# A change to a kernel

A Trainium2 kernel in raw Bass. Each change is traced through the code before it is run; then its result is given, and at the end why.

## The inputs

From the reference program:

~~~python
kernel_name = 'mk_flamingo_gated_d1_seqx_r8_32d50c'
~~~

The reference program's inputs, by name, type and shape:

~~~text
x: float32 [8, 256, 128]
ctx_1024: float32 [8, 256, 128]
g_xattn: float32 [1]
g_ffn: float32 [1]
L0_ffn_Wqkv: float32 [6, 128, 3072]
L0_ffn_q_scale: float32 [6, 64]
L0_ffn_k_scale: float32 [6, 64]
L0_ffn_Wo: float32 [6, 1024, 128]
L0_ffn_ln_g: float32 [6, 128]
L0_ffn_ln_b: float32 [6, 128]
L0_ffn_W1: float32 [6, 128, 682]
L0_ffn_b1: float32 [6, 682]
L0_ffn_W2: float32 [6, 341, 128]
L0_ffn_b2: float32 [6, 128]
~~~

## The kernel

This version passes the check below. Parts that the changes do not touch are left out, as marked.

~~~python
from contextlib import ExitStack
import concourse.bass as bass
from concourse import mybir
F32 = mybir.dt.float32
BF16 = mybir.dt.bfloat16
ALU = mybir.AluOpType
ACT = mybir.ActivationFunctionType
AX_X = mybir.AxisListType.X
P = 128
NB = 8
SEQ = 256
TILES = SEQ // P
D = 128
DEPTH = 6
HEADS = 16
DH = 64
HALF = DH // 2
WIN = 32
NWT = P // WIN
INNER = HEADS * DH
BLK = INNER // P
FF = int(D * 4 * 2 / 3)
FC = [(0, 128), (128, 128), (256, FF - 256)]
ONE = FF - 256
CH = 512
HPC = CH // DH
# ... lines 27 to 37 stand in the diff
                    c_cos, c_sin, c_mask, c_ident, c_shift, c_carry, out):
    x_v = x.rearrange("b (t p) d -> p (b t) d", p=P)
    ctx_v = ctx.rearrange("b (t p) d -> p (b t) d", p=P)
    out_v = out.rearrange("b (t p) d -> p (b t) d", p=P)
    with ExitStack() as es:
        def sb(name, shape, dtype=F32):
            return es.enter_context(nc.sbuf_tensor(name, shape, dtype))
        def bank(name, shape):
            return es.enter_context(nc.psum_tensor(name, shape, F32))
        def sem(name):
            return es.enter_context(nc.semaphore(name))
        Wqkv = sb("Wqkv", [P, 2, 3 * INNER])
        Wo = sb("Wo", [P, 2, BLK, D])
# ... lines 51 to 53 left out
        G = sb("G", [P, DEPTH])
        Bt = sb("Bt", [P, DEPTH])
        TA = sb("TA", [P, DEPTH, TILES * 2 * DH])
        TB = sb("TB", [P, DEPTH, TILES * 2 * DH])
        mask = sb("mask", [P, TILES, 2 * WIN])
        maskb = sb("maskb", [P, TILES, 2 * WIN], BF16)
# ... lines 60 to 62 left out
        carry = sb("carry", [P, P])
        negh = sb("negh", [P, NB * TILES])
        gates = sb("gates", [P, 2])
# ... lines 66 to 72 stand in the diff
        RN = sb("RN", [P, TILES, 2, HEADS])
        T1 = sb("T1", [P, T1S, CH])
        T2 = sb("T2", [P, T2S, CH])
        QT = sb("QT", [P, BLK, SEQ])
        KT = sb("KT", [P, BLK, WIN + SEQ])
        V = sb("V", [P, 2, TILES, INNER])
        PB = sb("PB", [P, TILES, HEADS, 2 * WIN])
        NMX = sb("NMX", [P, TILES, HEADS])
# ... lines 81 to 87 stand in the diff
        XN = sb("XN", [P, TILES, D])
        XNT = sb("XNT", [P, SEQ])
        BS = sb("BS", [P, TILES, 6])
        MV = sb("MV", [P, TILES, 2])
        RV = sb("RV", [P, TILES])
        NMR = sb("NMR", [P, TILES])
        G1 = sb("G1", [P, 2, SEQ])
        U = sb("U", [P, len(FC), SEQ])
        pt = PT[:, :, :, :, :].rearrange("p t a i q -> p (t a i q)")
        BSa = pt[:, 0:NB * TILES * 6].rearrange("p (i n) -> p i n", n=6)
        MVa = pt[:, 128:128 + NB * TILES * 2].rearrange("p (i n) -> p i n", n=2)
        RVa = pt[:, 192:192 + NB * TILES]
        cosc = pt[:, 256:256 + TILES * 2 * DH]
        sinc = pt[:, 512:512 + TILES * 2 * DH]
        CTX = T2[:, 0:4, :].rearrange("p a n -> p (a n)").rearrange("p (k d) -> p k d", d=D)
# ... lines 103 to 105 left out
        XCT = [OTS[:, 2 * i:2 * i + 2, :].rearrange("p a n -> p (a n)") for i in range(2)]
        Us = [OTS[:, 4 + 2 * i:6 + 2 * i, :].rearrange("p a n -> p (a n)") for i in range(2)]
        Gs = [PB[:, i, 0:HPC, :].rearrange("p h n -> p (h n)") for i in range(2)]
        KB = [bank(f"KB{i}", [P, CH]) for i in range(2)]
# ... lines 110 to 115 stand in the diff
        M0t = M0[:, 0:TILES * D].rearrange("p (t d) -> p t d", t=TILES)
        x_in = sem("x_in")
        ctx_in = sem("ctx_in")
# ... lines 119 to 125 left out
        zeroed = sem("zeroed")
# ... lines 127 to 139 left out
        f_o = sem("f_o")
        f_x1 = sem("f_x1")
        bf_done = sem("bf_done")
        xt_mm = sem("xt_mm")
        yt_ready = sem("yt_ready")
        chunk_mm = sem("chunk_mm")
        v_evac = sem("v_evac")
        sq_done = sem("sq_done")
        rope_done = sem("rope_done")
        sq_summed = sem("sq_summed")
        added = sem("added")
        ss_clamped = sem("ss_clamped")
        norms = sem("norms")
        rn_ready = sem("rn_ready")
        qk_ready = sem("qk_ready")
        tq_mm = sem("tq_mm")
        tq_evac = sem("tq_evac")
        ot_mm = sem("ot_mm")
        ot_evac = sem("ot_evac")
        sims_mm = sem("sims_mm")
        s_max = sem("s_max")
        s_shifted = sem("s_shifted")
        p_exp = sem("p_exp")
        p_sum = sem("p_sum")
# ... lines 164 to 170 stand in the diff
        xs_hi = sem("xs_hi")
        xs_lo = sem("xs_lo")
        bn_done = sem("bn_done")
# ... lines 174 to 195 left out
        def layer(n):
            return n // NB
        def after(eng, s, count):
            if count > 0:
                eng.wait_ge(s, count)
# ... lines 201 to 203 left out
        def live(n):
            return 0 <= n < NBL
        def either(eng, *users):
            for n, s, count in users:
                if live(n):
                    eng.wait_ge(s, count)
                    return
        block = es.enter_context(nc.Block())
        @block.sync
        def _(sp):
            sp.dma_start(X1[:, :, :], x_v).then_inc(x_in, 16)
            sp.dma_start(CTX, ctx_v).then_inc(ctx_in, 16)
            for l in range(DEPTH):
                sp.dma_start(QS[:, l, 0:DH], wide(q_scale[l:l + 1, :], 0, P)).then_inc(scale_in, 16)
                sp.dma_start(QS[:, l, DH:2 * DH], wide(k_scale[l:l + 1, :], 0, P)).then_inc(scale_in, 16)
            sp.dma_start(ident[:, :], c_ident).then_inc(const_in, 16)
            sp.dma_start(shift[:, :], c_shift).then_inc(const_in, 16)
            sp.dma_start(carry[:, :], c_carry).then_inc(const_in, 16)
            sp.dma_start(cosc, c_cos).then_inc(const_in, 16)
            sp.dma_start(sinc, c_sin).then_inc(const_in, 16)
            sp.dma_start(mask[:, :, :].rearrange("p t n -> p (t n)"), c_mask).then_inc(const_in, 16)
            sp.dma_start(gates[:, 0:1], wide(g_xattn.rearrange("(a n) -> a n", a=1), 0, P)).then_inc(const_in, 16)
            sp.dma_start(gates[:, 1:2], wide(g_ffn.rearrange("(a n) -> a n", a=1), 0, P)).then_inc(const_in, 16)
            sp.dma_start(G[:, :], ln_g).then_inc(small_in, 16)
            sp.dma_start(Bt[:, :], ln_b).then_inc(small_in, 16)
            sp.dma_start(B1[:, :, :, :].rearrange("p l h c -> p (l h c)"), b1).then_inc(small_in, 16)
            def load_qkv(l, third):
                cols = slice(third * INNER, (third + 1) * INNER)
                sp.dma_start(Wqkv[:, l % 2, cols], wqkv[l, :, cols]).then_inc(wqkv_in, 16)
            def load_wo(l):
                sp.dma_start(Wo[:, l % 2, :, :], wo[l, :, :].rearrange("(k p) d -> p k d", p=P)).then_inc(wo_in, 16)
            def load_ffn(l):
                sp.dma_start(W1[:, l % 2, :], w1[l, :, :]).then_inc(ffn_in, 16)
                for c, (f0, fn) in enumerate(FC):
                    sp.dma_start(W2[0:fn, l % 2, c, :], w2[l, f0:f0 + fn, :]).then_inc(ffn_in, 16)
                sp.dma_start(W2[ONE:ONE + 1, l % 2, 2, :], b2[l:l + 1, :]).then_inc(ffn_in, 16)
            for l in range(2):
                for third in range(3):
                    load_qkv(l, third)
                load_wo(l)
                load_ffn(l)
                if l == 0:
# ... lines 246 to 268 stand in the diff
                        sp.wait_ge(wqkv_in, 16 * 3 * l)
                        sp.wait_ge(chunk_mm, 12 * NB * (l - 1))
                        load_qkv(l, m % NB - 1)
                    elif m % NB == 4:
                        sp.wait_ge(wo_in, 16 * l)
                        sp.wait_ge(pj_mm, NB * (l - 1))
                        load_wo(l)
                    elif m % NB == 5:
                        sp.wait_ge(ffn_in, 16 * 5 * l)
                        sp.wait_ge(po_mm, NB * (l - 1))
                        load_ffn(l)
            for i, (t0, t1) in enumerate(PARTS):
                sp.wait_ge(o_ready, i + 1)
                sp.dma_start(out_v[:, t0:t1, :], Y[:, t0:t1, :]).then_inc(out_done, 16)
            sp.wait_ge(out_done, 16 * len(PARTS))
        @block.tensor
        def _(pe):
            mm, tr = pe.matmul, pe.transpose
            def first(n, odd, a, b, c):
                if b:
# ... lines 289 to 291 left out
                    for f in range(TILES):
                        last = mm(FP[1 - odd][:, f * SEQ:(f + 1) * SEQ], xct[:, SEQ + f * P:SEQ + (f + 1) * P],
                                  xct[:, 0:SEQ], start=True, stop=True)
                    last.then_inc(f_h, 1)
                if c:
                    pe.wait_ge(f_u, n - 1)
                    after(pe, f_x1, n - 2)
                    for t in range(TILES):
                        for f in range(TILES):
                            last = mm(KB[odd][:, t * D:(t + 1) * D],
                                      Us[odd][:, f * SEQ + t * P:f * SEQ + (t + 1) * P], CTs[odd][:, f, :],
                                      start=(f == 0), stop=(f == TILES - 1))
                    last.then_inc(f_o, 1)
                if a:
                    pe.wait_ge(f_xn, n + 1)
                    pe.wait_ge(f_cts, n + 1)
                    after(pe, f_ev, n - 1)
                    for t in range(TILES):
                        tr(TQ[odd][:, t * P:(t + 1) * P], XNs[odd][:, t, :], ident[:, :])
                        last = tr(TQ[odd][:, SEQ + t * P:SEQ + (t + 1) * P], CTs[odd][:, t, :], ident[:, :])
                    last.then_inc(f_tr, 1)
            pe.wait_ge(const_in, 16 * 8)
            pipeline(first, NB, 2)
            pe.wait_ge(f_x1, NB)
# ... lines 316 to 354 stand in the diff
                pe.wait_ge(y_ready, n + 1)
                after(pe, u_done, 3 * (n - 3))
                for t in range(TILES):
                    last = tr(M1[:, t * P:(t + 1) * P], Y[:, (n % NB) * TILES + t, :], ident[:, :])
                last.then_inc(xt_mm, 1)
            def qkv(n, i):
                if not live(n):
                    return
                t, c = CHUNKS[i]
                if i == 0:
                    pe.wait_ge(yt_ready, n + 1)
                    pe.wait_ge(wqkv_in, 16 * 3 * (layer(n) + 1))
# ... lines 367 to 405 stand in the diff
                for blk in range(BLK):
                    for w in range(NWT):
                        for a in range(2):
                            rows = slice(DH * a, DH * a + DH)
                            c = t * P + w * WIN
# ... lines 411 to 446 stand in the diff
                    for blk in range(BLK):
                        last = mm(M0t[:, t, :], OTS[:, blk, t * P:(t + 1) * P], Wo[:, layer(m) % 2, blk, :],
                                  start=(blk == 0), stop=(blk == BLK - 1))
                last.then_inc(pj_mm, 1)
            def shifted(q):
                if not live(q):
                    return
                either(pe, (q + 3, yt_ready, q + 4), (q - 1, u_done, 3 * q))
                pe.wait_ge(yc_ready, q + 1)
                fx = M1[:, 0:TILES * HALF * 2].rearrange("p (t d) -> p t d", t=TILES)
                mm(fx, shift[:, :], YC[:, q % 2, :, D // 2:D], start=True, stop=False, skip_group_check=True)
                mm(fx[:, 1, :], carry[:, :], YC[:, q % 2, 0, D // 2:D], start=False, stop=True,
                   skip_group_check=True).then_inc(fx_mm, 1)
            def turn_xn(q):
# ... lines 461 to 463 left out
                for t in range(TILES):
                    last = tr(M1[:, t * P:(t + 1) * P], XN[:, t, :], ident[:, :])
                last.then_inc(ft_mm, 1)
            def ffn_in_mm(q, c):
                if not live(q):
                    return
                f0, fn = FC[c]
                if c == 0:
                    pe.wait_ge(xnt_ready, q + 1)
                    pe.wait_ge(ffn_in, 16 * 5 * (layer(q) + 1))
                elif c == 1:
                    pe.wait_ge(y_ready, NB + q)
                else:
                    pe.wait_ge(u_done, 3 * q + 1)
                for half in range(2):
                    last = mm(HB[c][0:fn, half * SEQ:(half + 1) * SEQ],
                              W1[:, layer(q) % 2, half * FF + f0:half * FF + f0 + fn], XNT[:, :],
                              start=True, stop=True)
                last.then_inc(h_mm, 1)
            def ffn_out_mm(q):
                if not live(q):
                    return
                pe.wait_ge(u_done, 3 * q + 3)
                if live(q + 1):
                    pe.wait_ge(yc_ready, q + 2)
                for t in range(TILES):
                    for k in range(len(FC)):
                        rows = P if k < 2 else ONE + 1
                        last = mm(M0t[:, t, :], U[0:rows, k, t * P:(t + 1) * P], W2[0:rows, layer(q) % 2, k, :],
                                  start=(k == 0), stop=(k == len(FC) - 1))
                last.then_inc(po_mm, 1)
# ... lines 495 to 497 left out
        def _(act):
# ... lines 499 to 501 left out
            f(maskb[:, :, :], mask[:, :, :], ACT.Copy).then_inc(bf_done, 1)
            f(identb[:, :], ident[:, :], ACT.Copy).then_inc(bf_done, 1)
            act.wait_ge(ctx_in, 16)
            def first(n, odd, a, b, c):
                if b:
                    act.wait_ge(f_h, n)
                    f(Gs[1 - odd], FP[1 - odd], ACT.Gelu).then_inc(f_gelu, 1)
                if a:
                    after(act, f_o, n - 1)
                    f(CTs[odd][:, :, :], CTX[:, batch(n), :], ACT.Copy).then_inc(f_cts, 1)
                    act.wait_ge(f_tr, n + 1)
# ... lines 513 to 560 stand in the diff
                act.wait_ge(ss_clamped, m + 1)
                f(RC[:, :, :, :], RC[:, :, :, :], ACT.Sqrt).then_inc(norms, 1)
            def low_half(q):
                if not live(q):
                    return
                act.wait_ge(yc_ready, q + 1)
                f(XS[:, :, 0:D // 2], YC[:, q % 2, :, 0:D // 2], ACT.Copy).then_inc(xs_lo, 1)
            def high_half(q):
                if not live(q):
                    return
                act.wait_ge(fx_mm, q + 1)
                f(XS[:, :, D // 2:D], M1[:, 0:TILES * D // 2].rearrange("p (t d) -> p t d", t=TILES),
                  ACT.Copy).then_inc(xs_hi, 1)
            def normalize_xs(q):
                if not live(q):
                    return
                act.wait_ge(rv_done, q + 1)
                act.wait_ge(nmr_done, q + 1)
                for t in range(TILES):
                    last = f(XN[:, t, :], XS[:, t, :], ACT.Identity, bias=NMR[:, t:t + 1], scale=RV[:, t:t + 1])
                last.then_inc(xn_ready, 1)
            def evac_xn(q):
                if not live(q):
                    return
                act.wait_ge(ft_mm, q + 1)
                act.wait_ge(small_in, 16 * 3)
                f(XNT[:, :], M1[:, 0:SEQ], ACT.Identity, bias=Bt[:, layer(q):layer(q) + 1],
                  scale=G[:, layer(q):layer(q) + 1]).then_inc(xnt_ready, 1)
            def gelu(q, k):
                if not live(q):
                    return
                fn = FC[k][1]
# ... lines 593 to 611 stand in the diff
                act.wait_ge(s_shifted, 2 * m + t + 1)
                f(PB[:, t, :, :], PB[:, t, :, :], ACT.Exp).then_inc(p_exp, 1)
            def evac_v(n, i):
                if not live(n):
                    return
# ... lines 617 to 636 stand in the diff
                for t in range(TILES):
                    i = (n % NB) * TILES + t
                    last = dve.bn_stats(BSa[:, i, :], X1[:, i, :])
                last.then_inc(f_stats, 1)
            def means(k):
                dve.wait_ge(f_stats, (k + 1) * NB)
                for i in range(NB * TILES):
                    last = dve.bn_aggr(MVa[:, i, :], BSa[:, i, :])
                last.then_inc(f_mv, 1)
            def normalize(to, i):
                return ts(to, X1[:, i, :], MVa[:, i, 0:1], RVa[:, i:i + 1],
                          ALU.subtract, ALU.mult)
            def first(n, odd, a, b, c):
                if a:
                    after(dve, f_tr, n - 1)
                    for t in range(TILES):
                        last = normalize(XNs[odd][:, t, :], (n % NB) * TILES + t)
                    last.then_inc(f_xn, 1)
                if b:
                    dve.wait_ge(f_gelu, n)
                    after(dve, f_o, n - 2)
                    tt(Us[1 - odd], FP[1 - odd], Gs[1 - odd], ALU.mult).then_inc(f_u, 1)
                if c:
                    dve.wait_ge(f_o, n - 1)
                    stt(out=X1[:, batch(n - 2), :], in0=KB[odd][:, 0:TILES * D].rearrange("p (t d) -> p t d", t=TILES),
                        scalar=tg[:, 0:1], in1=X1[:, batch(n - 2), :], op0=ALU.mult, op1=ALU.add).then_inc(f_x1, 1)
# ... lines 663 to 671 left out
            for l in range(DEPTH):
                for t in range(TILES):
                    cols = slice(t * 2 * DH, (t + 1) * 2 * DH)
                    tt(TA[:, l, cols], cosc[:, cols], QS[:, l, :], ALU.mult)
                    last = tt(TB[:, l, cols].rearrange("p (c s d) -> p c s d", c=2, s=2),
                              sinc[:, cols].rearrange("p (c s d) -> p c s d", c=2, s=2),
                              qs[:, l, :, ::-1, :], ALU.mult)
            last.then_inc(tab_done, 1)
            dve.wait_ge(f_rv, 1)
            dve.wait_ge(tanh_done, 1)
            pipeline(first, NB, 2)
            means(1)
            dve.wait_ge(f_rv, 2)
            for i in range(NB * TILES):
                last = normalize(Y[:, i, :], i)
                if i % TILES == TILES - 1:
# ... lines 688 to 726 stand in the diff
                if not live(m):
                    return
                dve.wait_ge(norms, m + 1)
                dve.reciprocal(RN[:, :, :, :], RC[:, :, :, :]).then_inc(rn_ready, 1)
            def add_heads(m):
                if not live(m):
                    return
                dve.wait_ge(pj_mm, m + 1)
                tt(YC[:, m % 2, :, :], M0t, Y[:, batch(m), :], ALU.add).then_inc(yc_ready, 1)
            def turned(m, t):
# ... lines 737 to 743 stand in the diff
                if not live(n):
                    return
                t, c = ROPES[i]
                h = c // 2
# ... lines 748 to 754 stand in the diff
                   wide(TA[:, layer(n):layer(n) + 1, tab], 1, HPC), ALU.mult)
                tt(T2[:, (8 * n + i) % T2S, :].rearrange("p (k s d) -> p k s d", k=HPC, s=2),
                   raw.rearrange("p (k s d) -> p k s d", k=HPC, s=2)[:, :, ::-1, :],
                   wide(TB[:, layer(n):layer(n) + 1, tab].rearrange("p a (s d) -> p a s d", s=2), 1, HPC),
                   ALU.mult).then_inc(rope_done, 1)
            def squares_sum(n, i):
                if not live(n):
                    return
                t, c = ROPES[i]
                dve.wait_ge(sq_done, 8 * n + i + 1)
                after(dve, ss_clamped, n)
                dve.tensor_reduce(SSQ[:, t, c // 2, (c % 2) * HPC:(c % 2 + 1) * HPC],
                                  SQ[:, i % SQS, :].rearrange("p (k d) -> p k d", k=HPC), AX_X, ALU.add
                                  ).then_inc(sq_summed, 1)
            def stats(q):
                if not live(q):
                    return
                dve.wait_ge(xs_hi, q + 1)
                dve.wait_ge(xs_lo, q + 1)
                for t in range(TILES):
                    last = dve.bn_stats(BS[:, t, :], XS[:, t, :])
                last.then_inc(bn_done, 1)
                dve.wait_ge(bn_done, q + 1)
                for t in range(TILES):
                    last = dve.bn_aggr(MV[:, t, :], BS[:, t, :])
                last.then_inc(mv_done, 1)
# ... lines 781 to 794 left out
            def sums(m, t):
                if not live(m):
                    return
                dve.wait_ge(p_exp, 2 * m + t + 1)
                dve.tensor_reduce(SS[:, t, :], PB[:, t, :, :], AX_X, ALU.add).then_inc(p_sum, 1)
            def inverse_sums(m, t):
                if not live(m):
                    return
                dve.wait_ge(p_sum, 2 * m + t + 1)
                dve.reciprocal(RS[:, t, :], SS[:, t, :]).then_inc(p_rsum, 1)
            def gated(q, k):
                if not live(q):
                    return
                fn = FC[k][1]
                dve.wait_ge(g_ready, 3 * q + k + 1)
                stt(out=U[0:fn, k, :], in0=HB[k][0:fn, 0:SEQ], scalar=B1[0:fn, layer(q), 0, k:k + 1],
                    in1=G1[0:fn, k % 2, :], op0=ALU.add, op1=ALU.mult).then_inc(u_done, 1)
            def add_ffn(q):
                if not live(q):
                    return
                dve.wait_ge(po_mm, q + 1)
                dve.wait_ge(yc_ready, q + 1)
                tt(Y[:, batch(q), :], M0t, YC[:, q % 2, :, :], ALU.add).then_inc(y_ready, 1)
            def finish(i):
                t0, t1 = PARTS[i]
                dve.wait_ge(y_ready, NBL + t1 // TILES)
                stt(out=Y[:, t0:t1, :], in0=Y[:, t0:t1, :], scalar=tg[:, 1:2], in1=X1[:, t0:t1, :],
                    op0=ALU.mult, op1=ALU.add).then_inc(o_ready, 1)
# ... lines 823 to 826 left out
        def _(pool):
            tt, ts = pool.tensor_tensor, pool.tensor_scalar
            pool.memset(negh[:, :], -0.5).then_inc(zeroed, 1)
            pool.wait_ge(zeroed, 4)
            def power(rv, mv, eps_done, k, done):
# ... lines 832 to 840 stand in the diff
            def step(n):
                scale(n - 1, 0)
# ... lines 843 to 864 stand in the diff
                pool.wait_ge(mv_done, q + 1)
                ts(NMR[:, :], MV[:, :, 0], -1.0, None, ALU.mult).then_inc(nm_done, 1)
                power(RV[:, :], MV[:, :, 1], var_eps, q, rv_done)
# ... lines 868 to 870 left out
            def norm(m, t):
                if not live(m):
                    return
                pool.wait_ge(p_rsum, 2 * m + t + 1)
                tt(PB[:, t, :, :], PB[:, t, :, :],
                   wide(RS[:, t, :].rearrange("p (h a) -> p h a", a=1), 2, 2 * WIN), ALU.mult).then_inc(p_ready, 1)
            def clamp(n):
                if not live(n):
                    return
                pool.wait_ge(sq_summed, 8 * n + 8)
                ts(RC[:, :, :, :], SSQ[:, :, :, :], 1e-24, None, ALU.max).then_inc(ss_clamped, 1)
            def add(n, i):
                if not live(n):
                    return
                pool.wait_ge(rope_done, 8 * n + i + 1)
                v = T1[:, (8 * n + i) % T1S, :]
                tt(v, v, T2[:, (8 * n + i) % T2S, :], ALU.add).then_inc(added, 1)
            def scale(m, i):
                if not live(m):
                    return
                t, c = ROPES[i]
                if i == 0:
                    pool.wait_ge(rn_ready, m + 1)
                pool.wait_ge(added, 8 * m + i + 1)
                v = T1[:, (8 * m + i) % T1S, :].rearrange("p (k d) -> p k d", k=HPC)
                r = RN[:, t, c // 2, (c % 2) * HPC:(c % 2 + 1) * HPC]
                tt(v, v, wide(r.rearrange("p (h a) -> p h a", a=1), 2, DH), ALU.mult).then_inc(qk_ready, 1)
# ... lines 898 to 901 left out
def constants():
    import numpy as np
    f = np.float32
    half = np.arange(0, DH, 2, dtype=f)
# ... lines 906 to 910 left out
    scale = (base[None, :] ** power[:, None]).astype(f)
# ... lines 912 to 937 left out
    for half in range(2):
# ... lines 939 to 953 left out
~~~

## The check

Each version is built for the chip and then run in the instruction-level simulator with its race detector on. The run must end, and the outputs must be finite and agree with the reference within bounds. A version can fail by a data race, a semaphore race, a deadlock, NaN or inf, wrong values, a read of memory that it has not written, or a refusal by the build. The simulator fills memory that was never written with NaN and refuses most reads of bytes that still belong to an earlier tile.

## Change 1, to the kernel above

~~~diff
--- before.py
+++ after.py
@@ -27,11 +27,11 @@
 NBL = NB * DEPTH
 EPS = 1e-5
 QK_SCALE = 8.0
-CHUNKS = [(0, 0), (0, 1), (0, 2), (0, 3), (1, 0), (0, 4), (0, 5), (1, 4), (1, 1), (1, 5), (1, 2), (1, 3)]
+CHUNKS = [(0, 0), (0, 1), (0, 2), (0, 3), (1, 0), (0, 4), (0, 5), (1, 1), (1, 4), (1, 2), (1, 3), (1, 5)]
+KBS = (0, 1, 0, 1, 0, 1, 1, 0, 1, 0, 1, 0)
 ROPES = [c for c in CHUNKS if c[1] < 4]
 T1S = 12
 T2S = 6
-TURNS = (0, 1, 0, 1, 0, 1, 1, 0)
 SQS = 4
 PARTS = [(0, 12), (12, 16)]
 def flamingo_kernel(nc, x, ctx, g_xattn, g_ffn, wqkv, q_scale, k_scale, wo, ln_g, ln_b, w1, b1, w2, b2,
@@ -66,7 +66,7 @@
         tg = sb("tg", [P, 2])
         X1 = sb("X1", [P, NB * TILES, D])
         Y = sb("Y", [P, NB * TILES, D])
-        YT = sb("YT", [P, SEQ])
+        YT = sb("YT", [P, 2, SEQ])
         SQ = sb("SQ", [P, SQS, CH])
         SSQ = sb("SSQ", [P, TILES, 2, HEADS])
         RC = sb("RC", [P, TILES, 2, HEADS])
@@ -81,7 +81,8 @@
         SS = sb("SS", [P, TILES, HEADS])
         RS = sb("RS", [P, TILES, HEADS])
         PT = sb("PT", [P, TILES, 2, HEADS, WIN])
-        BAND = [sb("BAND0", [P, NWT + 1, HEADS, WIN]), sb("BAND1", [P, NWT, HEADS, WIN])]
+        PW = sb("PW", [P, TILES, 2, HEADS, WIN])
+        VW = sb("VW", [P, TILES, INNER])
         OTS = sb("OTS", [P, BLK, SEQ])
         YC = sb("YC", [P, 2, TILES, D])
         XS = sb("XS", [P, TILES, D])
@@ -110,6 +111,7 @@
         TQ = [bank(f"TQ{i}", [P, CH]) for i in range(2)]
         SP = bank("SP", [P, 2, BLK, 2 * WIN])
         FP = [SP[:, i, :, :].rearrange("p k n -> p (k n)") for i in range(2)]
+        OB = FP
         M0 = bank("M0", [P, CH])
         M1 = bank("M1", [P, CH])
         HB = [M1, M0, M1]
@@ -164,7 +166,8 @@
         p_rsum = sem("p_rsum")
         p_ready = sem("p_ready")
         p_turned = sem("p_turned")
-        band_in = [sem("band_in0"), sem("band_in1")]
+        pw_in = [sem("pw_in0"), sem("pw_in1")]
+        vw_in = sem("vw_in")
         pj_mm = sem("pj_mm")
         yc_ready = sem("yc_ready")
         fx_mm = sem("fx_mm")
@@ -246,23 +249,32 @@
                     sp.wait_ge(wqkv_in, 16 * 3)
                     sp.wait_ge(wo_in, 16)
                     sp.wait_ge(ffn_in, 16 * 5)
-            def band(t, half, w, kt, v, column):
-                sp.dma_start(BAND[kt][WIN * v:WIN * v + WIN, column, :, :],
-                             PT[WIN * w:WIN * w + WIN, t, half, :, :]).then_inc(band_in[t], 16)
-            def bands(m, t):
+            def place(t, half, w, to, parity):
+                sp.dma_start(PW[WIN * to:WIN * to + WIN, t, parity, :, :],
+                             PT[WIN * w:WIN * w + WIN, t, half, :, :]).then_inc(pw_in[t], 16)
+            def places(m, t):
                 sp.wait_ge(p_turned, 2 * m + t + 1)
                 if t == 0:
-                    sp.wait_ge(zeroed, 5)
-                    after(sp, ot_mm, 4 * m)
-                else:
-                    band(1, 0, 0, 0, NWT - 1, NWT)
+                    after(sp, ot_mm, 2 * m)
                 for w in range(NWT):
-                    band(t, 1, w, t, w, w)
-                for w in range(1, NWT):
-                    band(t, 0, w, t, w - 1, w)
+                    place(t, 1, w, w, w % 2)
+                    place(t, 0, w, w + 1 if w % 2 == 0 else w - 1, w % 2)
+            def values(m):
+                if not live(m):
+                    return
+                sp.wait_ge(v_evac, 4 * m + 4)
+                sp.wait_ge(zeroed, 5)
+                after(sp, ot_mm, 2 * m)
+                for w in (0, 2):
+                    sp.dma_start(VW[WIN * w:WIN * w + WIN, :, :], V[WIN * w:WIN * w + WIN, m % 2, :, :]
+                                 ).then_inc(vw_in, 16)
+                sp.dma_start(VW[WIN * 3:WIN * 4, :, :], V[WIN:WIN * 2, m % 2, :, :]).then_inc(vw_in, 16)
+                sp.dma_start(VW[WIN:WIN * 2, 1, :], V[WIN * 3:WIN * 4, m % 2, 0, :]).then_inc(vw_in, 16)
+            values(0)
             for m in range(NBL):
-                bands(m, 0)
-                bands(m, 1)
+                places(m, 0)
+                places(m, 1)
+                values(m + 1)
                 l = m // NB + 1
                 if 2 <= l < DEPTH:
                     if 1 <= m % NB <= 3:
@@ -316,39 +328,37 @@
             pe.wait_ge(bf_done, 2)
             def step(n):
                 turn_y(n)
-                qkv(n - 1, 11)
-                project(n - 3)
+                turn(n - 1, 0)
                 qkv(n, 0)
+                turn(n - 1, 1)
                 qkv(n, 1)
-                shifted(n - 3)
-                ffn_out_mm(n - 4)
-                turn(n - 1, 0)
-                turn(n - 1, 1)
-                qkv(n, 2)
                 turn(n - 1, 2)
                 turn(n - 1, 3)
+                shifted(n - 3)
+                qkv(n, 2)
+                sims(n - 1, 0)
                 qkv(n, 3)
                 turn(n - 1, 4)
-                sims(n - 1, 0)
                 turn(n - 1, 5)
+                ffn_out_mm(n - 4)
                 attend(n - 2, 0)
                 turn(n - 1, 6)
                 qkv(n, 4)
                 turn(n - 1, 7)
                 attend(n - 2, 1)
+                qkv(n, 5)
+                qkv(n - 1, 11)
                 sims(n - 1, 1)
                 turn_xn(n - 3)
-                attend(n - 2, 2)
-                attend(n - 2, 3)
-                qkv(n, 5)
                 qkv(n, 6)
-                ffn_in_mm(n - 3, 0)
                 qkv(n, 7)
                 qkv(n, 8)
+                ffn_in_mm(n - 3, 0)
                 ffn_in_mm(n - 3, 1)
-                ffn_in_mm(n - 3, 2)
                 qkv(n, 9)
                 qkv(n, 10)
+                ffn_in_mm(n - 3, 2)
+                project(n - 2)
             def turn_y(n):
                 if not live(n):
                     return
@@ -367,39 +377,39 @@
                     after(pe, rope_done, 8 * n - 1)
                 elif i == 1:
                     after(pe, rope_done, 8 * n)
-                elif i < 7:
+                elif i < 6:
                     pe.wait_ge(rope_done, 8 * n + i - 1)
-                elif i < 9:
-                    pe.wait_ge(v_evac, 4 * n + i - 6)
+                elif i == 6:
+                    pe.wait_ge(v_evac, 4 * n + 1)
+                elif i == 7:
+                    either(pe, (n - 1, v_evac, 4 * n), (n, rope_done, 8 * n + 5))
+                elif i == 8:
+                    pe.wait_ge(v_evac, 4 * n + 2)
                 elif i == 9:
+                    pe.wait_ge(rope_done, 8 * n + 6)
+                elif i == 10:
                     pe.wait_ge(v_evac, 4 * n + 3)
-                elif i == 10:
-                    pe.wait_ge(rope_done, 8 * n + 6)
                 else:
-                    pe.wait_ge(v_evac, 4 * n + 4)
-                mm(KB[(i + 1) % 2][:, :], YT[:, t * P:(t + 1) * P], Wqkv[:, layer(n) % 2, c * CH:(c + 1) * CH],
+                    either(pe, (n + 1, rope_done, 8 * (n + 1) + 5), (n, rope_done, 8 * n + 7))
+                mm(KB[KBS[i]][:, :], YT[:, n % 2, t * P:(t + 1) * P], Wqkv[:, layer(n) % 2, c * CH:(c + 1) * CH],
                    start=True, stop=True).then_inc(chunk_mm, 1)
             def turn(m, g):
                 if not live(m):
                     return
                 pe.wait_ge(qk_ready, 8 * m + g + 1)
-                if g < 2:
-                    either(pe, (m - 2, ot_evac, 4 * (m - 2) + 3 + g), (m - 1, tq_evac, 8 * m - 1 + g))
-                elif g < 6:
-                    pe.wait_ge(tq_evac, 8 * m + g - 1)
-                elif g == 6:
-                    pe.wait_ge(tq_evac, 8 * m + 6)
-                else:
-                    after(pe, ot_evac, 4 * (m - 1) + 1)
+                after(pe, tq_evac, 8 * m + g - 1)
                 for k in range(4):
-                    last = tr(TQ[TURNS[g]][:, k * P:(k + 1) * P],
+                    last = tr(TQ[g % 2][:, k * P:(k + 1) * P],
                               T1[:, (8 * m + g) % T1S, k * P:(k + 1) * P], ident[:, :])
                 last.then_inc(tq_mm, 1)
             def sims(m, t):
                 if not live(m):
                     return
                 pe.wait_ge(tq_evac, 8 * m + 4 * t + 4)
-                after(pe, s_shifted, 2 * m + t)
+                if t == 0:
+                    after(pe, s_shifted, 2 * m)
+                else:
+                    either(pe, (m - 1, ot_evac, 2 * m), (m, s_shifted, 2 * m + 1))
                 for a in range(2):
                     mm(SP[:, a, :, :], identb[:, :], wide(maskb[:, t:t + 1, :], 1, BLK), start=True, stop=False,
                        skip_group_check=True)
@@ -411,36 +421,35 @@
                             last = mm(SP[WIN * w:WIN * w + WIN, a, blk, :], QT[rows, blk, c:c + WIN],
                                       KT[rows, blk, c:c + 2 * WIN], start=False, stop=True, skip_group_check=True)
                 last.then_inc(sims_mm, 1)
-            def attend(m, k):
-                if not live(m):
-                    return
-                if k == 0:
-                    pe.wait_ge(band_in[0], 16 * 7 * (m + 1))
-                    pe.wait_ge(band_in[1], 16 * 8 * (m + 1))
-                    pe.wait_ge(v_evac, 4 * m + 4)
-                    either(pe, (m + 1, tq_evac, 8 * (m + 1) + 5), (m - 1, ot_evac, 4 * m - 1))
-                elif k == 1:
-                    either(pe, (m + 1, tq_evac, 8 * (m + 1) + 7), (m - 1, ot_evac, 4 * m))
-                elif k == 2:
-                    either(pe, (m + 1, tq_evac, 8 * (m + 1) + 8), (m, ot_evac, 4 * m + 1))
+            def attend(m, r):
+                if not live(m):
+                    return
+                if r == 0:
+                    pe.wait_ge(pw_in[0], 16 * 8 * (m + 1))
+                    pe.wait_ge(pw_in[1], 16 * 8 * (m + 1))
+                    pe.wait_ge(vw_in, 16 * 4 * (m + 1))
+                    if live(m + 1):
+                        pe.wait_ge(s_shifted, 2 * m + 3)
                 else:
-                    pe.wait_ge(ot_evac, 4 * m + 2)
-                for j in range(2):
-                    blk = 2 * k + j
-                    for a in range(2):
-                        h = 2 * blk + a
-                        i = a * BLK + blk
-                        o = TQ[k % 2][DH * a:DH * a + DH, j * SEQ:(j + 1) * SEQ]
-                        mm(o[:, P:SEQ].rearrange("p (w q) -> p w q", q=WIN), V[:, m % 2, 1, h * DH:(h + 1) * DH],
-                           BAND[1][:, :, i, :], start=True, stop=False, skip_group_check=True)
-                        last = mm(o[:, 0:P + WIN].rearrange("p (w q) -> p w q", q=WIN),
-                                  V[:, m % 2, 0, h * DH:(h + 1) * DH], BAND[0][:, :, i, :],
-                                  start=False, stop=True, skip_group_check=True)
+                    pe.wait_ge(ot_evac, 2 * m + 1)
+                for j in range(BLK // 2):
+                    for t in range(TILES):
+                        for parity in range(2):
+                            for a in range(2):
+                                h = 2 * (BLK // 2 * r + j) + a
+                                i = a * BLK + BLK // 2 * r + j
+                                for g in range(2):
+                                    rows = slice(DH * g, DH * g + DH)
+                                    v = V[rows, m % 2, t, h * DH:(h + 1) * DH] if parity else \
+                                        VW[rows, t, h * DH:(h + 1) * DH]
+                                    c = j * P + t * DH + parity * WIN
+                                    last = mm(OB[g][DH * a:DH * a + DH, c:c + WIN], v, PW[rows, t, parity, i, :],
+                                              start=True, stop=True)
                 last.then_inc(ot_mm, 1)
             def project(m):
                 if not live(m):
                     return
-                pe.wait_ge(ot_evac, 4 * m + 4)
+                pe.wait_ge(ot_evac, 2 * m + 2)
                 after(pe, u_done, 3 * m - 1)
                 pe.wait_ge(wo_in, 16 * (layer(m) + 1))
                 for t in range(TILES):
@@ -513,48 +522,45 @@
                     f(XCT[odd], TQ[odd][:, :], ACT.Copy).then_inc(f_ev, 1)
             pipeline(first, NB, 2)
             def step(n):
+                roots(n - 1)
                 evac_y(n)
-                roots(n - 1)
+                evac_turned(n - 1, 0)
                 square(n, 0)
+                evac_turned(n - 1, 1)
+                low_half(n - 3)
                 square(n, 1)
-                low_half(n - 3)
-                evac_turned(n - 1, 0)
-                evac_turned(n - 1, 1)
-                high_half(n - 3)
-                square(n, 2)
                 evac_turned(n - 1, 2)
                 evac_turned(n - 1, 3)
+                square(n, 2)
+                high_half(n - 3)
+                square(n, 3)
                 evac_turned(n - 1, 4)
-                square(n, 3)
                 evac_turned(n - 1, 5)
+                exps(n - 1, 0)
                 evac_o(n - 2, 0)
+                square(n, 4)
                 evac_turned(n - 1, 6)
+                normalize_xs(n - 3)
                 evac_turned(n - 1, 7)
-                square(n, 4)
                 evac_o(n - 2, 1)
-                normalize_xs(n - 3)
-                exps(n - 1, 0)
-                evac_xn(n - 3)
-                evac_o(n - 2, 2)
-                exps(n - 1, 1)
+                evac_v(n - 1, 3)
                 evac_v(n, 0)
                 evac_v(n, 1)
+                evac_xn(n - 3)
+                square(n, 5)
+                exps(n - 1, 1)
+                evac_v(n, 2)
                 gelu(n - 3, 0)
-                square(n, 5)
-                evac_v(n, 2)
                 gelu(n - 3, 1)
-                evac_o(n - 2, 3)
-                gelu(n - 3, 2)
-                evac_v(n, 3)
                 square(n, 6)
                 square(n, 7)
+                gelu(n - 3, 2)
             def evac_y(n):
                 if not live(n):
                     return
                 act.wait_ge(xt_mm, n + 1)
-                after(act, chunk_mm, 12 * n)
-                f(YT[0:D // 2, :], M1[0:D // 2, 0:SEQ], ACT.Copy)
-                f(YT[D // 2:D, 1:SEQ], M1[D // 2:D, 0:SEQ - 1], ACT.Copy).then_inc(yt_ready, 1)
+                f(YT[0:D // 2, n % 2, :], M1[0:D // 2, 0:SEQ], ACT.Copy)
+                f(YT[D // 2:D, n % 2, 1:SEQ], M1[D // 2:D, 0:SEQ - 1], ACT.Copy).then_inc(yt_ready, 1)
             def roots(m):
                 if not live(m):
                     return
@@ -593,19 +599,20 @@
                 act.wait_ge(h_mm, 3 * q + k + 1)
                 f(G1[0:fn, k % 2, :], HB[k][0:fn, SEQ:2 * SEQ], ACT.Gelu,
                   bias=B1[0:fn, layer(q), 1, k:k + 1]).then_inc(g_ready, 1)
-            def evac_o(m, k):
-                if not live(m):
-                    return
-                act.wait_ge(ot_mm, 4 * m + k + 1)
-                f(OTS[:, 2 * k:2 * k + 2, :], TQ[k % 2][:, :].rearrange("p (k n) -> p k n", k=2),
-                  ACT.Copy).then_inc(ot_evac, 1)
+            def evac_o(m, r):
+                if not live(m):
+                    return
+                act.wait_ge(ot_mm, 2 * m + r + 1)
+                to = OTS[:, BLK // 2 * r:BLK // 2 * (r + 1), :]
+                f(to.rearrange("p j (t g c) -> p g (j t) c", t=TILES, g=2),
+                  SP[:, :, :, :], ACT.Copy).then_inc(ot_evac, 1)
             def evac_turned(m, g):
                 if not live(m):
                     return
                 act.wait_ge(tq_mm, 8 * m + g + 1)
                 to, c0 = (QT, g // 4 * P) if g // 2 % 2 == 0 else (KT, WIN + g // 4 * P)
                 f(to[:, 4 * (g % 2):4 * (g % 2) + 4, c0:c0 + P],
-                  TQ[TURNS[g]][:, :].rearrange("p (k n) -> p k n", k=4), ACT.Copy).then_inc(tq_evac, 1)
+                  TQ[g % 2][:, :].rearrange("p (k n) -> p k n", k=4), ACT.Copy).then_inc(tq_evac, 1)
             def exps(m, t):
                 if not live(m):
                     return
@@ -617,20 +624,20 @@
                 t, c = ((0, 4), (0, 5), (1, 4), (1, 5))[i]
                 k = CHUNKS.index((t, c))
                 act.wait_ge(chunk_mm, 12 * n + k + 1)
-                f(V[:, n % 2, t, (c - 4) * CH:(c - 3) * CH], KB[(k + 1) % 2][:, :], ACT.Copy).then_inc(v_evac, 1)
+                f(V[:, n % 2, t, (c - 4) * CH:(c - 3) * CH], KB[KBS[k]][:, :], ACT.Copy).then_inc(v_evac, 1)
             def square(n, i):
                 if not live(n):
                     return
                 k = CHUNKS.index(ROPES[i])
                 act.wait_ge(chunk_mm, 12 * n + k + 1)
                 after(act, sq_summed, 8 * n + i + 1 - SQS)
-                f(SQ[:, i % SQS, :], KB[(k + 1) % 2][:, :], ACT.Square).then_inc(sq_done, 1)
+                f(SQ[:, i % SQS, :], KB[KBS[k]][:, :], ACT.Square).then_inc(sq_done, 1)
             for n in range(NBL + 3):
                 step(n)
         @block.vector
         def _(dve):
             tt, ts, stt = dve.tensor_tensor, dve.tensor_scalar, dve.scalar_tensor_tensor
-            dve.memset(YT[D // 2:D, 0:1], 0.0).then_inc(zeroed, 1)
+            dve.memset(YT[D // 2:D, :, 0:1], 0.0).then_inc(zeroed, 1)
             dve.memset(U[P // 2:P, 2, :], 1.0).then_inc(zeroed, 1)
             dve.memset(KT[:, :, 0:WIN], 0.0).then_inc(zeroed, 1)
             def batch_stats(n):
@@ -688,39 +695,39 @@
                     last.then_inc(y_ready, 1)
             dve.wait_ge(tab_done, 1)
             def step(n):
-                inverse_norms(n - 1)
-                add_heads(n - 3)
-                turned(n - 2, 1)
                 rope(n, 0)
                 rope(n, 1)
                 squares_sum(n, 0)
-                squares_sum(n, 1)
                 rope(n, 2)
-                stats(n - 3)
-                rope(n, 3)
-                add_ffn(n - 4)
                 maxima(n - 1, 0)
                 shifts(n - 1, 0)
+                stats(n - 3)
+                add_ffn(n - 4)
+                rope(n, 3)
+                squares_sum(n, 1)
+                rope(n, 4)
+                sums(n - 1, 0)
                 squares_sum(n, 2)
-                rope(n, 4)
+                squares_sum(n, 3)
+                inverse_sums(n - 1, 0)
+                squares_sum(n, 4)
                 maxima(n - 1, 1)
                 shifts(n - 1, 1)
-                sums(n - 1, 0)
-                inverse_sums(n - 1, 0)
+                rope(n, 5)
                 sums(n - 1, 1)
-                squares_sum(n, 3)
-                squares_sum(n, 4)
+                inverse_sums(n - 1, 1)
+                squares_sum(n, 5)
                 gated(n - 3, 0)
-                inverse_sums(n - 1, 1)
-                rope(n, 5)
                 gated(n - 3, 1)
-                gated(n - 3, 2)
-                squares_sum(n, 5)
-                turned(n - 1, 0)
                 squares_sum(n, 6)
                 squares_sum(n, 7)
+                turned(n - 1, 0)
+                gated(n - 3, 2)
+                inverse_norms(n)
                 rope(n, 6)
                 rope(n, 7)
+                turned(n - 1, 1)
+                add_heads(n - 2)
                 if n == NBL + 2:
                     finish(0)
             def inverse_norms(m):
@@ -737,7 +744,7 @@
                 if not live(m):
                     return
                 dve.wait_ge(p_ready, 2 * m + t + 1)
-                after(dve, band_in[t], 16 * (7 + t) * m)
+                after(dve, pw_in[t], 16 * 8 * m)
                 dve.transpose(PT[:, t, :, :, :], PB[:, t, :, :].rearrange("p i (h j) -> p h i j", h=2)
                               ).then_inc(p_turned, 1)
             def rope(n, i):
@@ -748,7 +755,7 @@
                 k = CHUNKS.index(ROPES[i])
                 dve.wait_ge(sq_done, 8 * n + i + 1)
                 after(dve, added, 8 * n + i + 1 - T2S)
-                raw = KB[(k + 1) % 2][:, :]
+                raw = KB[KBS[k]][:, :]
                 tab = slice((t * 2 + h) * DH, (t * 2 + h + 1) * DH)
                 tt(T1[:, (8 * n + i) % T1S, :].rearrange("p (k d) -> p k d", k=HPC),
                    raw.rearrange("p (k d) -> p k d", k=HPC),
@@ -832,9 +839,7 @@
                 ts(rv, mv, EPS, None, ALU.add).then_inc(eps_done, 1)
                 pool.wait_ge(eps_done, k + 1)
                 tt(rv, rv, negh[:, 0:rv.shape[1]], ALU.pow).then_inc(done, 1)
-            for i in range(2):
-                last = pool.memset(BAND[i][:, :, :], 0.0)
-            last.then_inc(zeroed, 1)
+            pool.memset(VW[:, :, :], 0.0).then_inc(zeroed, 1)
             for k in range(2):
                 pool.wait_ge(f_mv, k + 1)
                 power(RVa[:, :], MVa[:, :, 1], f_eps, k, f_rv)
@@ -843,22 +848,22 @@
                 scale(n - 1, 1)
                 scale(n - 1, 2)
                 scale(n - 1, 3)
+                add(n - 1, 5)
+                add(n - 1, 6)
                 scale(n - 1, 4)
                 scale(n - 1, 5)
+                scale(n - 1, 6)
+                add(n, 0)
                 add(n - 1, 7)
-                scale(n - 1, 6)
                 scale(n - 1, 7)
                 inverse_deviation(n - 3)
-                add(n, 0)
                 add(n, 1)
                 add(n, 2)
                 add(n, 3)
+                norm(n - 1, 0)
                 add(n, 4)
-                norm(n - 1, 0)
-                add(n, 5)
+                clamp(n)
                 norm(n - 1, 1)
-                clamp(n)
-                add(n, 6)
             def inverse_deviation(q):
                 if not live(q):
                     return
~~~

### Trace

1. The hunks in order.
 - Constants: `CHUNKS` is reordered, `KBS` names each chunk's KB bank, and `TURNS` goes.
 - Tiles: YT gets two slots. BAND gives way to PW and VW. `OB = FP` puts attention output in the two SP banks.
 - Semaphores: pw_in[0..1] and vw_in replace band_in.
 - SP queue: `place`, `places` and `values` build PW and VW.
 - PE `step` is reordered, with qkv(n-1,11) now after qkv(n,5). The waits of `qkv`, `turn` and `sims` change, `attend` is rewritten in two rounds, and `project` waits 2*m+2.
 - ACT `step` is reordered, `evac_y` loses its chunk_mm wait, and `evac_o` reads SP.
 - DVE and Pool steps are reordered, the zero memset is VW's, and `inverse_norms(n)` and `add_heads(n - 2)` shift.

2. PW placement. w=0 sends half 1 to rows 0-31 and half 0 to rows 32-63, parity 0. w=1 sends half 1 to rows 32-63 and half 0 to rows 0-31, parity 1. Windows 2 and 3 repeat this in rows 64-127. Parity 1 multiplies V rows 64g..64g+63 (previous window, then own), which matches. Parity 0 uses VW: rows 0-31 and 64-95 are own windows, rows 96-127 are V window 1, and rows 32-63 at t=1 are V window 3 of t=0. At t=0 those rows stay at the memset zero. Values line up and every VW byte is written.

3. Is the VW memset ordered before the DMAs? Zeroed gets three DVE increments, negh's and VW's, five in all; `sp.wait_ge(zeroed, 5)` closes it. Can vw_in or pw_in counts mix across m? The next batch waits for ot_mm 2(m+1), and attend(m,0) has already waited for 64(m+1) on vw_in and 128(m+1) on each pw_in, so each batch is full before the next starts.

4. OB banks. SP is 2*8*64*4 = 4096 bytes per partition, two banks. Row tile g writes only `OB[g]`, so the two row tiles never share a bank, the case in which the Trainium skill's PSUM page says two TensorE writes collide. Each matmul is a whole sum with `start=True`, and clearing bits leaves neighbouring data intact. Columns j*128 + t*64 + parity*32 cover 0..511. `evac_o` maps (g, j t, c) to t*128 + g*64 + c in OTS, the right query.

5. SP reuse. attend(n-2,0) waits for s_shifted 2(n-2)+3, which is shifts(n-1,0). Round 1 waits for ot_evac 2m+1. sims(n-1,1) waits for ot_evac 2(n-1), the second evacuation of n-2. Closed. V slot reuse: evac_v(n,0) follows evac_o(n-2,1) on ACT, which waited for the last attend of n-2. Closed.

6. KB reuse in step 0. Banks for chunks 0..10 are 0,1,0,1,0,1,1,0,1,0,1. Chunk 6 waits for v_evac 1 (chunk 5), chunk 7 for rope_done 5 (chunk 4), chunk 8 for v_evac 2, chunk 9 for rope_done 6, chunk 10 for v_evac 3. All match the previous reader of the bank.

7. Does the chunk_mm count still name the chunk? Each `qkv` ends in `.then_inc(chunk_mm, 1)`. Readers wait for `12 * n + k + 1`, which assumes issue in index order within n, all of n-1 first. The removed line had qkv(n-1,11) before qkv(n,0). Now step 0 issues qkv(0,0..10), so the count is 11. In step 1, qkv(1,0) makes 12, (1,1) 13, (1,2) 14, (1,3) 15, (1,4) 16, (1,5) 17, and only then (0,11) 18. Waits for chunks 0 to 5 of n=1 are met one chunk late. Chunk 11's is met early.

8. Does the lateness block anything? Step 1 on ACT: roots(0), evac_y(1), evac_turned(0,0), square(1,0), which needs 13 and is met by qkv(1,1). Ahead of that on PE is turn(0,1), whose `tq_evac` wait is `8 * m + g - 1` = 0, so ACT does not hold it. Ahead of it are turn(0,2), needing tq_evac 1, and turn(0,3), needing 2; evac_turned(0,0) and (0,1) stand before square(1,1). Passes.

9. square(1,2) needs 15, from qkv(1,3). Ahead on PE is sims(0,0), needing tq_evac 4, and evac_turned(0,0..3) all precede square(1,2). qkv(1,3) needs rope_done 10, rope(1,1), whose square has run. Passes.

10. square(1,3): `ROPES[3]` is (0,3), k = 3, and the wait is chunk_mm 16. Only qkv(1,4) raises it from 15 to 16. PE order between qkv(1,3) and qkv(1,4) is turn(0,4), turn(0,5), the not-live ffn_out_mm and attend, then turn(0,6). turn(0,6) executes `after(pe, tq_evac, 8 * m + g - 1)` = 5. The fifth tq_evac comes from evac_turned(0,4). On ACT that call stands after square(n,3), so tq_evac is 4 while square(1,3) waits. Could another increment help? Only evac_turned raises tq_evac, and qkv(0,11) is behind qkv(1,5) on PE. The circle is closed: ACT holds at chunk_mm 16, PE at tq_evac 5.

11. Is step 1 reached at all? turn(0,0) needs qk_ready 1 and hence rn_ready 1: squares_sum(0,7), clamp(0), then roots(0) at ACT step 1, then inverse_norms(0) at the end of DVE step 0. square(0,7) needs chunk_mm 11, which step 0 supplies. rope(0,6) and rope(0,7) then need added 1 and 2, supplied by Pool's step 0. Yes.

12. The early side of step 7: evac_v(0,3) waits for chunk_mm 12, met by qkv(1,0) before qkv(0,11) writes KB0. That would leave a read of KB0 racing a PE write, but it stands after evac_turned(0,4) on ACT, past the block.

13. The early count would be a race, yet it lies behind the circular wait of step 10. That wait depends on fixed queue orders and holds on every schedule. The forecast is a hang in step 1, with PE at turn(0,6) and ACT at square(1,3).

Verdict before the run: it deadlocks (chance of passing: 3 in 100).

### Result

The version failed with a data race.

~~~text
RaceCondition: Single-core race (core 0)
READ(T1) without proper synchronization with prior op WRITE(T1) which is Pool instruction #28, but this READ is only synchronized with Pool instructions through #27.
Prior Instruction I-29129 :  PL TensorTensor wait:S[rope_done]>=8 out=[dt.float32@T1_set+3584:[[6144, 128], [1, 512]]] in=[dt.float32@T1_set+3584:[[6144, 128], [1, 512]], dt.float32@T2_set+512:[[3072, 128], [1, 512]]] op=AluOpType.add  update:S[added]++1
Current Instruction I-29131 :  PL TensorTensor wait:S[added]>=8 out=[dt.float32@T1_set+3584:[[6144, 128], [1, 512]]] in=[dt.float32@T1_set+3584:[[6144, 128], [1, 512]], dt.float32@RN_set+56:[[64, 128], [1, 8], [0, 64]]] op=AluOpType.mult  update:S[qk_ready]++1
~~~

## Trying a fix

The message sets scale(0, 7) against add(0, 7), Pool instruction #28, on T1 slot 7; the wait `added` >= 8 covers Pool only through #27. Pool's step 0 runs add(0, 0) to add(0, 4). Step 1 runs add(0, 5), add(0, 6), add(1, 0), then add(0, 7). So add(1, 0) makes 8 and add(0, 7) makes 9. The new order of `add(n, 0)` and `add(n - 1, 7)` set this off. They must be swapped, which also restores the `added` counts in `rope`. The same slip is in `chunk_mm`: qkv(n-1, 11) follows qkv(n, 5), while readers count in index order. Steps 7 and 10 hold. Chunk 11 needs its own semaphore, with eleven per n on `chunk_mm`; this keeps the PE order and KB banks. SP's Wqkv wait needs both.

~~~diff
--- before.py
+++ after.py
@@ -146,4 +146,5 @@
         yt_ready = sem("yt_ready")
         chunk_mm = sem("chunk_mm")
+        tail_mm = sem("tail_mm")
         v_evac = sem("v_evac")
         sq_done = sem("sq_done")
@@ -280,5 +281,6 @@
                     if 1 <= m % NB <= 3:
                         sp.wait_ge(wqkv_in, 16 * 3 * l)
-                        sp.wait_ge(chunk_mm, 12 * NB * (l - 1))
+                        sp.wait_ge(chunk_mm, 11 * NB * (l - 1))
+                        sp.wait_ge(tail_mm, NB * (l - 1))
                         load_qkv(l, m % NB - 1)
                     elif m % NB == 4:
@@ -393,5 +395,5 @@
                     either(pe, (n + 1, rope_done, 8 * (n + 1) + 5), (n, rope_done, 8 * n + 7))
                 mm(KB[KBS[i]][:, :], YT[:, n % 2, t * P:(t + 1) * P], Wqkv[:, layer(n) % 2, c * CH:(c + 1) * CH],
-                   start=True, stop=True).then_inc(chunk_mm, 1)
+                   start=True, stop=True).then_inc(tail_mm if i == 11 else chunk_mm, 1)
             def turn(m, g):
                 if not live(m):
@@ -624,5 +626,8 @@
                 t, c = ((0, 4), (0, 5), (1, 4), (1, 5))[i]
                 k = CHUNKS.index((t, c))
-                act.wait_ge(chunk_mm, 12 * n + k + 1)
+                if i == 3:
+                    act.wait_ge(tail_mm, n + 1)
+                else:
+                    act.wait_ge(chunk_mm, 11 * n + k + 1)
                 f(V[:, n % 2, t, (c - 4) * CH:(c - 3) * CH], KB[KBS[k]][:, :], ACT.Copy).then_inc(v_evac, 1)
             def square(n, i):
@@ -630,5 +635,5 @@
                     return
                 k = CHUNKS.index(ROPES[i])
-                act.wait_ge(chunk_mm, 12 * n + k + 1)
+                act.wait_ge(chunk_mm, 11 * n + k + 1)
                 after(act, sq_summed, 8 * n + i + 1 - SQS)
                 f(SQ[:, i % SQS, :], KB[KBS[k]][:, :], ACT.Square).then_inc(sq_done, 1)
@@ -854,6 +859,6 @@
                 scale(n - 1, 5)
                 scale(n - 1, 6)
+                add(n - 1, 7)
                 add(n, 0)
-                add(n - 1, 7)
                 scale(n - 1, 7)
                 inverse_deviation(n - 3)
~~~

With the swap, `added` reaches 8 only through add(0, 7). Chunks 0 to 10 keep index order on `chunk_mm`, so square(1, 3) waits for 11 + 3 + 1 = 15, which qkv(1, 3) supplies before turn(0, 6). evac_v(n, 3) waits for chunk 11 itself, which also orders the reuse of YT. One more semaphore is used. The remaining risks are a left-out reader of `chunk_mm` and another fault behind the first message; a walk through the printed queues shows no circle. Chance of passing: 77 in 100.

The patched version passed the check.

The run confirms the patch as a whole, in the simulator and not on a chip; neither half was tested alone. It cures both miscounts and gives up only the place of `add(n, 0)` ahead of `add(n - 1, 7)`; it still stands ahead of `scale(n - 1, 7)`, as the change put it. "They must be swapped" is too strong: waits with the real counts would also do. "SP's Wqkv wait needs both" is false: `values(m + 1)` has already waited for `v_evac` 4(m+1)+4, past those chunks.

## Why change 1 failed

The deciding rule is the one behind the message: a Pool read of a Pool write needs a wait or an explicit drain that covers the write. A wait computed from an index is sure to cover it only while that count cannot be reached without it, as when increments follow index order. Before the change `add(n - 1, 7)` stood ahead of `add(n, 0)`, so they did.

On a chip this pair is likely unharmed. Both instructions start at the same partition, so each Q7 core reads what it wrote itself, and the Trainium skill's GPSIMD page confines the stale read to partitions that a different core wrote. This was not run on a chip.

The trace in hindsight. No step unrolled Pool's step 1. Step 11 stopped at "supplied by Pool's step 0", and step 1 merely recorded the Pool reordering. Step 7 asked of `chunk_mm` whether a count still names its instruction. The same question for `added` was never put.

The hang of step 10 recounts correctly, but no run showed it, since the race was reported first and the patch mended both. Step 13 ranked it first without asking how far Pool gets. `add(1, 0)` needs `rope_done` 9, hence `square(1, 0)` at `chunk_mm` 13, which `qkv(1, 1)` supplies, so Pool reaches `scale(0, 7)` despite the hang.

By the code, the patched version has neither the hang nor the early count of step 12: `square(1, 3)` waits for `chunk_mm` 15, which `qkv(1, 3)` supplies ahead of `turn(0, 6)`, and `evac_v(0, 3)` waits for `tail_mm` 1, which `qkv(0, 11)` alone supplies.

To carry over. When a change reorders calls across pipeline steps, recount on every queue each semaphore whose wait is computed from an index, and check that the value cannot be reached before the instruction that the wait is for has finished, and that no increment it needs is itself held up behind the wait. Before ranking a hang first, follow the queues that it leaves running.
